# A change to a kernel

A Trainium2 kernel in raw Bass. Each change is traced through the code before it is run; then its result is given, and at the end why.

## The inputs

From the reference program:

~~~python
kernel_name = 'mk_xattn_ffn_d2_seqx_r4_5df01b'
~~~

The reference program's inputs, by name, type and shape:

~~~text
x: float32 [2, 1024, 256]
ctx_1024: float32 [2, 154, 256]
mask_SxS2_fk1: float32 [1024, 154]
L0_xattn_Wq: float32 [256, 256]
L0_xattn_bq: float32 [256]
L0_xattn_Wk: float32 [256, 256]
L0_xattn_bk: float32 [256]
L0_xattn_Wv: float32 [256, 256]
L0_xattn_bv: float32 [256]
L0_ffn_w_router: float32 [16, 256]
L0_ffn_gate_up_proj: float32 [16, 256, 1024]
L0_ffn_down_proj: float32 [16, 512, 256]
L0_ffn_w_gate: float32 [512, 256]
L0_ffn_w_up: float32 [512, 256]
L0_ffn_w_down: float32 [256, 512]
L1_xattn_fm_w: float32 [16, 16]
L1_xattn_fm_b: float32 [16]
L1_xattn_fc_w: float32 [256, 512]
L1_xattn_fc_b: float32 [256]
L1_ffn_centroids: float32 [64, 256]
L1_ffn_expert_biases: float32 [64]
L1_ffn_Ws_up: float32 [256, 128]
L1_ffn_Ws_down: float32 [128, 256]
L1_ffn_W_up: float32 [64, 256, 128]
L1_ffn_W_down: float32 [64, 128, 256]
~~~

## The kernel

This version passes the check below. Parts that the changes do not touch are left out, as marked.

~~~python
import math
from contextlib import ExitStack
import concourse.bass as bass
from concourse import mybir
F32 = mybir.dt.float32
F16 = mybir.dt.float16
I32 = mybir.dt.int32
U32 = mybir.dt.uint32
ALU = mybir.AluOpType
ACT = mybir.ActivationFunctionType
X_AXIS = mybir.AxisListType.X
P = 128
BANK = 512
LN_EPS = 1e-5
MASKED = -1000000000.0
def build(nc, x, ctxT, mask, WqT, bq, Wk, bk, Wv, bv, w_routerT, gate_up, down, w_gateT, w_upT, w_downT,
          fm_wT, fm_b, fc_wT, fc_b, centroidsT, expert_biases, Ws_up, Ws_down, W_up, W_down, out):
    TOK, D = x.shape
    NB, _, S2 = ctxT.shape
    NT = TOK // P
    TPB = NT // NB
    KC = D // P
    SL = S2 - P
    QS = float(D) ** -0.5
    E0, _, F2 = gate_up.shape
    F0 = F2 // 2
    FC0 = F0 // P
    E1, _, F1 = W_up.shape
    TOP1 = 8
    HD = fm_b.shape[0]
    NH = D // HD
    FD = 2 * HD
    HG = P // FD
    NG = NH // HG
    NX0 = 32
    NX1 = 192
    assert NX0 >= E0 - 1 + TOK // P and NX1 >= E1 - 1 + TOK * TOP1 // P
    RING = 8
    GROUPS0, GROUPS1 = NX0 // RING, NX1 // RING
    scaled0 = nc.dram_tensor("scaled0", [TOK, D], F32).ap()
    routed0 = nc.dram_tensor("routed0", [NX0 * P, D], F32).ap()
    XW = D + 2 * E1
    PAY = 4
# ... lines 44 to 53 stand in the diff
            return ctx.enter_context(nc.sbuf_tensor(name, shape, dt))
        sems = {}
        STEPS = {}
        for shared, names in (
            ("attention0_psum", ("xn1T_ps", "s0_ps", "p0T_ps", "attn0_ps")),
            ("ffn0_psum", ("lg0_ps", "gate0_ps", "rank0_ps", "up0_ps", "ffn0_ps")),
            ("attention0_sbuf", ("xn1T", "p0", "p0T")),
            ("ffn0_sbuf", ("sg0", "th0")),
            ("softmax0_steps", ("s0", "nm0", "rinv0")),
            ("norm2_steps", ("x1", "stats2", "mv2", "var2", "xn2")),
            ("router0_steps", ("lg0", "best0", "best_i0", "top0", "sel0", "sgd0", "score0", "xs0")),
            ("hidden0_steps", ("ha0", "h0")),
            ("counts0_steps", ("rank0", "sel_sum0")),
            ("projection1_psum", ("invT_ps", "fc_ps", "xn4T_ps", "lg1_ps", "ffn1_ps", "rank1_ps")),
            ("query1_psum", ("xn3T_ps", "qf_ps")),
            ("norm3_steps", ("x2", "stats3", "mv3", "var3", "xn3", "x2b")),
            ("norm4_steps", ("x3", "stats4", "mv4", "var4", "xn4")),
            ("router1_steps", ("hs1", "biased", "best1", "rep1", "sel1", "sig_d1", "place1", "sig1")),
            ("weights1_steps", ("w_exp1", "w_sig", "w_sel", "w_sum")),
            ("shares1_steps", ("w_sume", "w_inv")),
            ("keys1_steps", ("key1", "sel_sum1", "slots1", "slot1")),
# ... lines 75 to 81 stand in the diff
            for i, name in enumerate(names):
                STEPS[name] = (shared, i + 1, len(names))
        LATER = {}
        for k in range(RING):
            LATER[f"x1_in{k}"] = (f"rows_out{k}", 16 * GROUPS0)
        for i in range(4):
            LATER[f"sums_in{i}"] = (f"w0_in{i}", 32 * NX0 // 4)
        for i, (name, loads) in enumerate((("ctx_in", NB + 6), ("mask_in", 1), ("ffn0_in", 4), ("small1_in", 6))):
            LATER[f"sums_in{4 + i}"] = (name, 16 * loads)
        for k in range(RING):
            LATER[f"placed{k}"] = (f"rows_in{k}", 16 * GROUPS0)
        for name, before in (("x1T_ps", "x0T_ps"), ("x1T", "x0T"), ("up1_ps", "eg0_ps"), ("w_now", "sg0x"), ("h1T", "e0T"),
                             ("dn1_ps", "dn0"), ("y1_1", "y0")):
            LATER[name] = (before, NX0)
        def S(name):
            name = STEPS[name][0] if name in STEPS else name
            name = LATER[name][0] if name in LATER else name
            if name not in sems:
                sems[name] = ctx.enter_context(nc.semaphore(name))
            return sems[name]
        def nth(name, n):
            if name in LATER:
                return n + LATER[name][1]
            if name not in STEPS:
                return n
            _, step, steps = STEPS[name]
            return n * steps + (step - steps)
        def some(n):
            return not (isinstance(n, int) and n <= 0)
        X = sb("X", [P, NT, D])
# ... lines 112 to 124 left out
        var_eps = sb("var_eps", [P, 1])
        rstd = sb("rstd", [P, 1])
        stats4 = sb("stats4", [P, 6])
        mv4 = sb("mv4", [P, 2])
        var4 = sb("var4", [P, 1])
        rstd4 = sb("rstd4", [P, 1])
        small = sb("small", [P, 64])
        yg_odd = sb("yg_odd", [P, D])
        rank = sb("rank", [P, NT, E0])
        sel = sb("sel", [P, NT, E1], F16)
        weight = sb("weight", [P, NT, E1])
        sel_sum = sb("sel_sum", [P, E1], F16)
        tiles_of = sb("tiles_of", [P, 6])
        tiles16 = sb("tiles16", [P, 1 + P], F16)
        ended = sb("ended", [P, NX1], F16)
        base = sb("base", [P, E0])
        slots = sb("slots", [P, NT])
        slot_i = sb("slot_i", [P, NT], I32)
        tmp_i = sb("tmp_i", [P, NT], I32)
        slot_hi = sb("slot_hi", [P, NT])
        slot_lo = sb("slot_lo", [P, NT])
        token_of = sb("token_of", [P, NX0], I32)
        expert_of = sb("expert_of", [1, NX1], I32)
        key_l = sb("key_l", [2, P], F16)
        key_r = sb("key_r", [2, E1], F16)
        keys1 = sb("keys1", [P, E1])
        slots8 = sb("slots8", [P, TOP1])
        slot1 = sb("slot1", [P, NT * TOP1], I32)
        pos1 = sb("pos1", [1, NX1])
        expert_rep = sb("expert_rep", [E1, P])
# ... lines 155 to 163 stand in the diff
        log_scale = sb("log_scale", [P, 1])
        one_col = sb("one_col", [P, 1])
        den = sb("den", [P, 2, NH])
        inv = sb("inv", [P, NH])
        lg = sb("lg", [P, E1])
        lg2 = sb("lg2", [P, E1])
        best = sb("best", [P, 8])
        best_i = sb("best_i", [P, 8], U32)
        rsum = sb("rsum", [P, 1])
        rinv = sb("rinv", [P, 1])
        nm0 = sb("nm0", [P, 1])
        sg_e = sb("sg_e", [P, E1])
        sg_d = sb("sg_d", [P, E1])
        wsum = sb("wsum", [P, 2])
        nmax2 = sb("nmax2", [P, 2, HG])
        R = sb("R", [P, E1 * KC * P + E1 * D])
        Q = sb("Q", [P, 11264])
        def carver(region, at=0):
            where = [at]
            def take(*dims):
                n = 1
                for d in dims:
                    n *= d
                v = region[:, where[0]:where[0] + n]
                where[0] += n
                if len(dims) == 2:
                    v = v.rearrange("p (a b) -> p a b", a=dims[0])
                if len(dims) == 3:
                    v = v.rearrange("p (a b c) -> p a b c", a=dims[0], b=dims[1])
                if len(dims) == 4:
# ... lines 194 to 237 left out
        pay = q(PAY, XW)
        q = carver(Q)
        g1, y1 = q(RING, XW), q(RING, D)
        x1T, w_now, h1T = q(2, KC, P), q(2, KC, F1), q(4, P)
        active1, began1, row_at = q(NX1), q(NX1), q(NX1)
        sums1 = R[:, 0:SUMS * TOP1 * D].rearrange("p (n k d) -> p n k d", n=SUMS, k=TOP1)
        PS = ctx.enter_context(nc.psum_tensor("PS", [P, 8, BANK], F32))
        def bank(b):
            return PS[:, b, :]
# ... lines 247 to 257 left out
            body(0)
            with eng.Fori(1, groups - 1, 1) as n:
                body(n)
            body(groups - 1)
        def xn4(t):
            return pay[:, t % PAY, 0:D]
        def yg(u):
            return yg_odd[:, :] if u % 2 else yg_even
        def row(ap, t):
            return ap[:, bass.ts(t, 1), :].rearrange("p a d -> p (a d)")
        @block.sync
        def _(sp):
            for b in range(NB):
                sp.dma_start(cT[:, b], chunks(ctxT[b])).then_inc(S("ctx_in"), 16)
            for dst, src in ((wk, Wk), (wq, WqT), (wv, Wv)):
                sp.dma_start(dst, chunks(src)).then_inc(S("ctx_in"), 16)
            sp.dma_start(bkc, bk).then_inc(S("ctx_in"), 16)
            sp.dma_start(bqc, bq).then_inc(S("ctx_in"), 16)
            sp.dma_start(bvb, bv.partition_broadcast(P)).then_inc(S("ctx_in"), 16)
            sp.dma_start(msk, mask.rearrange("(t p) k -> p t k", p=P)).then_inc(S("mask_in"), 16)
            for dst, src in ((wr, w_routerT), (wg, w_gateT), (wu, w_upT), (wd, w_downT)):
                sp.dma_start(dst, chunks(src)).then_inc(S("ffn0_in"), 16)
            for dst, src in ((fcw, fc_wT), (wsu, Ws_up), (cen, centroidsT)):
                sp.dma_start(dst, chunks(src)).then_inc(S("small1_in"), 16)
            sp.dma_start(wsd, Ws_down).then_inc(S("small1_in"), 16)
            sp.dma_start(fcb, fc_b.partition_broadcast(P)).then_inc(S("small1_in"), 16)
            sp.dma_start(ebb, expert_biases.partition_broadcast(P)).then_inc(S("small1_in"), 16)
            sp.wait_ge(S("zeroed"), 1)
            for h in range(P // HD):
                dst = fm2[HD * h:HD * h + HD, h // HG, FD * (h % HG):FD * (h % HG) + HD]
# ... lines 288 to 294 stand in the diff
                at = slice(t * E1 // NT, (t + 1) * E1 // NT)
                sp.dma_start(queue1_pads[:, at], pads[:, :].unsqueeze(1).broadcast_to([P, E1 // NT, XW])).then_inc(S("pads_in"), 16)
            sp.wait_ge(S("expert_row"), 1)
            def load0(n, k):
                j = n * RING + k
                if some(j - WB + 1):
                    sp.wait_ge(S("dn0"), j - WB + 1)
                e = sp.value_load(expert_of[0:1, bass.ts(j, 1)], min_val=0, max_val=E0 - 1)
                gu, dn = expert_w[k % WB]
                sp.dma_start(gu, gate_up[bass.ts(e, 1), :, :].rearrange("a (c p) f -> p (a c) f", p=P)).then_inc(S(f"w0_in{k % WB}"), 16)
                sp.dma_start(dn, down[bass.ts(e, 1), :, :].rearrange("a (c p) f -> p (a c) f", p=P)).then_inc(S(f"w0_in{k % WB}"), 16)
            def out0(n, k):
                sp.wait_ge(S("y0"), n * RING + k + 1)
                sp.dma_start(routed0[bass.ts(n * RING + k, P), :], y0[:, k]).then_inc(S(f"rows_out{k}"), 16)
            def experts0(n):
                for k in range(RING):
                    load0(n, k)
                    if k >= WB:
                        out0(n, k - WB)
                    elif not (isinstance(n, int) and n == 0):
                        out0(n - 1, k + RING - WB)
            group_loop(sp, GROUPS0, experts0)
            for k in range(RING - WB, RING):
                out0(GROUPS0 - 1, k)
            sp.wait_ge(S("y0"), NX0)
            for k in range(RING):
                sp.wait_ge(S(f"rows_out{k}"), 16 * GROUPS0)
            sp.wait_ge(S("setup1_done"), 1)
            EB = 8
            for i in range(2):
                sp.wait_ge(S(f"yg{i}"), 16)
            for e in range(0, E1, EB):
                for c in range(KC):
                    sp.dma_start(w_up1[:, e:e + EB, c], W_up[e:e + EB, c * P:(c + 1) * P].rearrange("e p f -> p e f")).then_inc(S("w1_in"), 16)
            for e in range(0, E1, EB):
                if e == E1 - LATE:
                    sp.wait_ge(S("attention1_done"), 1)
                sp.dma_start(w_dn1[:, e:e + EB], W_down[e:e + EB].rearrange("e f d -> f e d")).then_inc(S("w1_in"), 16)
            for i in range(PAY):
                sp.wait_ge(S(f"queued{i}"), 16 * TOP1 * (NT // PAY))
            sp.wait_ge(S("pads_in"), 16 * NT)
            sp.wait_ge(S("row_of1"), nth("row_of1", 1))
            for j in range(NX1):
                if j % RING == 0:
                    _, at = nc.values_load_multi_w_load_instructions(row_of[0:1, j:j + RING], engines=(sp.engine,), min_val=0, max_val=E1 * QROWS - P,
                                                                     skip_runtime_bounds_check_because="the row names whole tiles of the regions alone")
                k = j % RING
                if j >= RING:
                    sp.wait_ge(S("x1T_ps"), nth("x1T_ps", j - RING + 1))
                    sp.wait_ge(S("w_col"), nth("w_col", j - RING + 1))
                sp.dma_start(g1[:, k, :], queue1[bass.ds(at[k], P), :]).then_inc(S(f"x1_in{k}"), 16)
            for k in range(RING):
                sp.wait_ge(S(f"placed{k}"), nth(f"placed{k}", 16 * (NX1 // RING)))
# ... lines 348 to 354 stand in the diff
            pe.matmul(bank(0)[0:E, 0:1], sel_sum[:, 0:E], ones16[:, 0:1], start=True, stop=True).then_inc(S("count_ps"), 1)
            pe.wait_ge(S("tiles"), 2 * (L + 1))
            pe.matmul(bank(1)[:, 0:E], tiles16[0:E, 1:1 + P], tri[0:E, 0:E], start=True, stop=True).then_inc(S("base_ps"), 1)
            pe.matmul(bank(2)[0:E, 0:1], triinc[0:E, 0:E], tiles16[0:E, 0:1], start=True, stop=True).then_inc(S("end_ps"), 1)
            pe.wait_ge(S("ended"), L + 1)
            pe.matmul(bank(3)[0:1, 0:NX], ones16[0:E, 0:1], ended[0:E, 0:NX], start=True, stop=True).then_inc(S("row_ps"), 1)
        def scalar_makes(k, L):
            return L == 1 and k % 2 == 1
        def route_vector(dve, key, one_lo, one_hi, E, NX, per, L):
            n = NT * per
            dve.wait_ge(S("count_ps"), nth("count_ps", L + 1))
            dve.tensor_copy(tiles_of[0:E, 0:1], bank(0)[0:E, 0:1]).then_inc(S("count"), 1)
            dve.wait_ge(S("count"), nth("count", L + 1))
            dve.tensor_scalar(small[0:E, 0:NT], step128[0:E, :], tiles_of[0:E, 0:1], 0.0, ALU.is_lt, ALU.add,
                              accum_out=tiles_of[0:E, 1:2]).then_inc(S("ntiles"), 1)
            dve.wait_ge(S("ntiles"), nth("ntiles", L + 1))
            dve.tensor_copy(tiles16[0:E, 0:1], tiles_of[0:E, 1:2]).then_inc(S("tiles"), 1)
            dve.tensor_scalar(tiles16[0:E, 1:1 + P], ones16[0:E, :], tiles_of[0:E, 1:2], None, ALU.mult).then_inc(S("tiles"), 1)
            dve.wait_ge(S("base_ps"), nth("base_ps", L + 1))
            dve.tensor_scalar(base[:, 0:E], bank(1)[:, 0:E], float(P), 1.0, ALU.mult, ALU.add).then_inc(S("base"), 1)
            dve.wait_ge(S("end_ps"), nth("end_ps", L + 1))
            dve.tensor_copy(tiles_of[0:E, 2:3], bank(2)[0:E, 0:1]).then_inc(S("end"), 1)
            dve.wait_ge(S("end"), nth("end", L + 1))
            dve.tensor_scalar(ended[0:E, 0:NX], iota16[0:E, 0:NX], tiles_of[0:E, 2:3], None, ALU.is_ge).then_inc(S("ended"), 1)
            dve.wait_ge(S("base"), L + 1)
            dve.tensor_tensor(key, rank[:, :, 0:E], base[:, 0:E].unsqueeze(1).broadcast_to([P, NT, E]), ALU.add).then_inc(S("key_all"), 1)
            dve.wait_ge(S("key_all"), nth("key_all", L + 1))
            dve.tensor_tensor(key, key, sel[:, :, 0:E], ALU.mult).then_inc(S("key"), 1)
            dve.wait_ge(S("key"), nth("key", L + 1))
            if per == 1:
# ... lines 385 to 397 left out
            dve.tensor_scalar(slot_lo[:, 0:n], slot_hi[:, 0:n], -float(P), -1.0, ALU.mult, ALU.add).then_inc(S("lo_"), 1)
# ... lines 399 to 401 left out
            def pair4(i, t=None):
                for k in range(4):
# ... lines 404 to 406 left out
                    if not scalar_makes(k, L):
                        dve.tensor_scalar(one_lo[:, k, :], iota16[:, 0:P], slot_lo[:, bass.ts(m, 1)], None, ALU.is_equal).then_inc(S("one_lo"), 1)
                    tok = token_id[:, bass.ts(m if t is None else t, 1)]
                    dve.tensor_scalar(one_hi[:, k, 0:NX], iota16[:, 0:NX], slot_hi[:, bass.ts(m, 1)], tok, ALU.is_equal, ALU.mult).then_inc(S("one_hi"), 1)
# ... lines 411 to 425 left out
        def _(pe):
# ... lines 427 to 582 left out
            pe.wait_ge(S("base"), 1)
# ... lines 584 to 795 left out
            def x1_T(j):
                k = j % RING
                pe.wait_ge(S(f"x1_in{k}"), nth(f"x1_in{k}", 16 * (j // RING + 1)))
                for c in range(KC):
                    i = pe.transpose(bank(j % 2)[:, c * P:(c + 1) * P], g1[:, k, c * P:(c + 1) * P], ident[:, :])
# ... lines 801 to 814 left out
            def down1(j, e):
# ... lines 816 to 818 left out
                pe.matmul(bank(6 + j % 2)[:, 0:D], h1T[:, j % 4, :], w_dn1[:, bass.ts(e, 1), :], start=True, stop=True).then_inc(S("dn1_ps"), 1)
# ... lines 820 to 834 left out
        def _(act):
# ... lines 836 to 841 left out
            for b in range(NB):
                for m in range(KC):
                    act.wait_ge(S("qk_ps"), KC * b + m + 1)
                    act.activation(qk[:, b, m, :], bank(4 + 2 * b + m)[:, 0:S2], ACT.Copy, scale=QS).then_inc(S("qk"), 1)
            for b in range(NB):
                act.wait_ge(S("bqk_ps"), b + 1)
                act.activation(bqk[0:1, b, :], bank(b)[0:1, 0:S2], ACT.Copy, scale=QS).then_inc(S("bqk"), 1)
            def xn1_T(u):
# ... lines 850 to 852 left out
                act.activation(xn1T.rearrange("p c n -> p (c n)"), bank(0)[:, 0:D], ACT.Copy).then_inc(S("xn1T"), 1)
# ... lines 854 to 860 left out
            def probs0_T(u):
# ... lines 862 to 864 left out
                act.activation(p0T.rearrange("p c n -> p (c n)"), bank(2)[:, 0:2 * P], ACT.Copy).then_inc(S("p0T"), 1)
            def xn2_T(u):
# ... lines 867 to 869 left out
                act.activation(xn2T.rearrange("p c n -> p (c n)"), bank(4)[:, 0:D], ACT.Copy).then_inc(S("xn2T"), 1)
            def score0(t):
# ... lines 872 to 874 left out
                act.activation(sg_e[:, 0:1], best[:, 0:1], ACT.Exp, scale=-1.0).then_inc(S("sg0"), 1)
            def gate0(t):
# ... lines 877 to 879 left out
                act.activation(th0, bank(5), ACT.Tanh, scale=0.5).then_inc(S("th0"), 1)
# ... lines 881 to 902 left out
            act.activation(fmc, bank(5)[:, 0:1], ACT.Copy).then_inc(S("fmc"), 1)
# ... lines 904 to 924 left out
            def x0_T(n, k):
# ... lines 926 to 929 left out
                act.activation(x0T[:, k % 2].rearrange("p c n -> p (c n)"), bank(4 + k % 2)[:, 0:D], ACT.Copy).then_inc(S("x0T"), 1)
# ... lines 931 to 945 left out
            def xn3_T(u):
# ... lines 947 to 949 left out
                act.activation(xn3T.rearrange("p c n -> p (c n)"), bank(5)[:, 0:D], ACT.Copy).then_inc(S("xn3T"), 1)
# ... lines 951 to 963 left out
            def probs1_T(t, g):
# ... lines 965 to 967 left out
                act.activation(leftT[0:SL * HG, g % 2], bank(5)[0:SL * HG, 0:P], ACT.Copy).then_inc(S("leftT"), 1)
            def xn4_T(t):
                act.wait_ge(S("xn4T_ps"), nth("xn4T_ps", t + 1))
                act.activation(xn4T.rearrange("p c n -> p (c n)"), bank(7)[:, 0:D], ACT.Copy).then_inc(S("xn4T"), 1)
            def oT_out(t):
# ... lines 973 to 975 left out
                act.activation(oT.rearrange("p g n -> p (g n)"), bank(6), ACT.Copy).then_inc(S("oT"), 1)
            def logits1(t):
# ... lines 978 to 980 left out
                act.activation(th1, bank(7)[:, E1:E1 + P], ACT.Tanh, scale=0.5).then_inc(S("th1"), 1)
                act.activation(row(weight, t), bank(7)[:, 0:E1], ACT.Exp, scale=-1.0).then_inc(S("aff"), 1)
# ... lines 983 to 997 left out
                if t >= 1:
                    xn4_T(t - 1)
                    logits1(t - 1)
                if t + 1 < NT:
                    probs1(t + 1, 1)
            for b in range(1, NB):
                key_exps(b)
                value_exps(b)
            xn3_T(0)
            features(0)
            for b in range(1, NB):
                left_exps(b)
            probs1(0, 0)
            probs1(0, 1)
            for t in range(NT):
                attention1(t)
            oT_out(NT - 1)
            xn4_T(NT - 1)
            logits1(NT - 1)
            def x1_T(j):
                act.wait_ge(S("x1T_ps"), nth("x1T_ps", j + 1))
                act.activation(x1T[:, j % 2].rearrange("p c n -> p (c n)"), bank(j % 2)[:, 0:D], ACT.Copy).then_inc(S("x1T"), 1)
            def silu1(j):
                act.wait_ge(S("up1_ps"), nth("up1_ps", j + 1))
                if j >= 4:
                    act.wait_ge(S("dn1_ps"), nth("dn1_ps", j - 3))
                act.activation(h1T[:, j % 4, :], bank(2 + j % 2)[:, 0:P], ACT.Silu).then_inc(S("h1T"), 1)
            def out_x1(j):
                k = j % RING
                act.wait_ge(S("dn1_ps"), nth("dn1_ps", j + 1))
# ... lines 1028 to 1034 stand in the diff
                if j < NX1:
                    silu1(j)
                if j + 2 < NX1:
                    x1_T(j + 2)
                if j >= 2 and j % 2 == 0:
                    out_x1(j - 2)
            for t in range(NT):
                act.wait_ge(S("final"), t + 1)
                act.dma_start(out_t[t], X[:, t, :]).then_inc(S("out_stored"), 16)
        @block.vector
        def _(dve):
            dve.memset(ones16[:, :], 1.0).then_inc(S("dve_const"), 1)
            dve.memset(ones_row[:, :], 1.0).then_inc(S("dve_const"), 1)
            dve.memset(neg_half[:, :], -0.5).then_inc(S("neg_half"), 1)
            dve.memset(fm2, 0.0).then_inc(S("zeroed"), 1)
            dve.memset(pads[:, :], 0.0).then_inc(S("pads_made"), 1)
            dve.memset(p0, 0.0).then_inc(S("dve_const"), 1)
            dve.memset(v0[:, :, 1, :], 0.0).then_inc(S("dve_const"), 1)
            dve.memset(sel_sum[:, :], 0.0).then_inc(S("dve_const"), 1)
            def stats1(i):
                dve.wait_ge(S("x_in"), 16 if i == 0 else 64)
                part = range(NT // 4 * i, NT // 4 * (i + 1))
                for t in part:
                    dve.bn_stats(weight[:, t, 0:6], X[:, t, :]).then_inc(S("stats1"), 1)
                for t in part:
                    dve.wait_ge(S("stats1"), t + 1)
                    dve.bn_aggr(mv_all[:, t, :], weight[:, t, 0:6]).then_inc(S("mv1"), 1)
                dve.wait_ge(S("mv1"), part[-1] + 1)
                dve.tensor_scalar(rstd_all[:, part[0]:part[-1] + 1], mv_all[:, part[0]:part[-1] + 1, 1], LN_EPS, None, ALU.add).then_inc(S("var1"), 1)
            dve.wait_ge(S("dve_const"), 5)
# ... lines 1065 to 1071 left out
            def norm1(u):
                if some(u):
                    dve.wait_ge(S("xn1T_ps"), nth("xn1T_ps", u))
                dve.tensor_scalar(xn1, row(X, u), row(mv_all, u)[:, 0:1], rstd_all[:, bass.ts(u, 1)], ALU.subtract, ALU.mult).then_inc(S("xn1"), 1)
            def softmax0(u, m):
# ... lines 1077 to 1079 left out
                dve.scalar_tensor_tensor(s0, row(msk, m), MASKED, bank(1)[:, 0:S2], ALU.mult, ALU.add).then_inc(S("s0"), 1)
                dve.wait_ge(S("s0"), nth("s0", u + 1))
                dve.tensor_reduce(nm0[:, :], s0, X_AXIS, ALU.max, negate=True).then_inc(S("nm0"), 1)
            def residual1(u):
# ... lines 1084 to 1087 left out
                dve.scalar_tensor_tensor(row(X, u), bank(3)[:, 0:D], rinv[:, :], row(X, u), ALU.mult, ALU.add).then_inc(S("x1"), 1)
# ... lines 1089 to 1098 left out
            def norm_apply(t, name, dst):
                dve.wait_ge(S("rstd" + name), t + 1)
                dve.tensor_scalar(dst, row(X, t), mv[:, 0:1], rstd[:, :], ALU.subtract, ALU.mult).then_inc(S("xn" + name), 1)
# ... lines 1102 to 1105 left out
            def router0(t):
# ... lines 1107 to 1129 left out
                dve.tensor_scalar(xs0, xn2, sg_d[:, 1:2], None, ALU.mult).then_inc(S("xs0"), 1)
# ... lines 1131 to 1134 left out
            def gated0(t):
                dve.wait_ge(S("th0"), nth("th0", t + 1))
                dve.scalar_tensor_tensor(a0, th0, 1.0, bank(5), ALU.add, ALU.mult).then_inc(S("ha0"), 1)
            def hidden0(t):
# ... lines 1139 to 1142 left out
                dve.scalar_tensor_tensor(h0.rearrange("p c n -> p (c n)"), a0, 0.5, bank(6), ALU.mult, ALU.mult).then_inc(S("h0"), 1)
# ... lines 1144 to 1190 left out
            for a in range(2):
                i = dve.tensor_scalar(fmv[:, a, :, 1, :], fmv[:, a, :, 0, :], -1.0, None, ALU.mult)
            fmrv = fmr[0:1, :].rearrange("p (h s e) -> p h s e", s=2, e=HD)
            dve.tensor_scalar(fmrv[:, :, 1, :], fmrv[:, :, 1, :], -1.0, None, ALU.mult).then_inc(S("fm_row"), 1)
# ... lines 1195 to 1199 left out
            def own_left(b):
                dve.wait_ge(S("vl"), b + 1)
                dve.wait_ge(S("head_of"), 1)
                for h in range(HG):
                    own = vl[0:SL * HG, b, :, :].rearrange("p (g h) v -> p g h v", h=HG)[:, :, h, :]
                    dve.tensor_scalar(own, own, head_of[0:SL * HG, h:h + 1], None, ALU.mult).then_inc(S("vl_own"), 1)
            own_left(0)
            def hidden_x0(n, k):
# ... lines 1208 to 1213 left out
                dve.tensor_tensor(e0T[:, p].rearrange("p c n -> p (c n)"), sg0[:, p], bank(2 + p), ALU.mult).then_inc(S("e0T"), 1)
# ... lines 1215 to 1257 left out
            def heads(t):
# ... lines 1259 to 1262 left out
                dve.tensor_tensor(ofT.rearrange("p g n -> p (g n)"), oT.rearrange("p g n -> p (g n)"), bank(7), ALU.mult).then_inc(S("of"), 1)
# ... lines 1264 to 1275 left out
            def norm4(t):
                if t >= PAY:
                    dve.wait_ge(S(f"queued{t % PAY}"), 16 * TOP1 * (t // PAY))
                dve.wait_ge(S("rstd4"), t + 1)
                dve.tensor_scalar(xn4(t), row(X, t), mv4[:, 0:1], rstd4[:, :], ALU.subtract, ALU.mult).then_inc(S("xn4"), 1)
            def router1(t):
# ... lines 1282 to 1286 left out
                dve.scalar_tensor_tensor(hs1T, th1, 1.0, bank(7)[:, E1:E1 + P], ALU.add, ALU.mult).then_inc(S("hs1"), 1)
# ... lines 1288 to 1301 left out
                dve.tensor_tensor_scan(pay[:, s, D + E1:XW].bitcast(I32), row(sel, t), row(sel, t), place0[:, t:t + 1], ALU.add, ALU.max).then_inc(S("place1"), 1)
                dve.wait_ge(S("sig_d1"), nth("sig_d1", t + 1))
                dve.reciprocal(pay[:, s, D:D + E1], pay[:, s, D:D + E1]).then_inc(S("sig1"), 1)
            def back_end1(t):
                dve.wait_ge(S("rank1_ps"), nth("rank1_ps", t + 1))
                dve.scalar_tensor_tensor(row(X, t), bank(7)[:, 0:D], 0.5, row(X, t), ALU.mult, ALU.add).then_inc(S("x3s"), 1)
                if some(t):
                    dve.wait_ge(S("slots1"), nth("slots1", t))
                dve.tensor_tensor(keys1[:, :], bank(7)[:, D:D + E1], row(sel, t), ALU.mult).then_inc(S("key1"), 1)
            def slots_of(t):
# ... lines 1312 to 1315 left out
                dve.tensor_scalar(slot1[:, t * TOP1:(t + 1) * TOP1], slots8[:, :], -1.0, None, ALU.add).then_inc(S("slot1"), 1)
# ... lines 1317 to 1384 left out
            step("start1")
            dve.tensor_scalar(began1[0:E1, :], iota16[0:E1, :], start, None, ALU.is_ge).then_inc(S("began1"), 1)
            step("began1")
            dve.scalar_tensor_tensor(active1[0:E1, :], iota16[0:E1, :], bank(1)[0:E1, 0:1], began1[0:E1, :], ALU.is_lt, ALU.mult).then_inc(S("active1"), 1)
            dve.tensor_tensor(origin, region0[:, :], count, ALU.add).then_inc(S("origin1"), 1)
            step("origin1")
            dve.scalar_tensor_tensor(first, bank(1)[0:E1, 0:1], -float(P), origin, ALU.mult, ALU.add).then_inc(S("first1"), 1)
            step("first1")
            dve.tensor_scalar(shift, first, FAR + P, None, ALU.add).then_inc(S("shift1"), 1)
            step("row1_ps")
            dve.tensor_tensor(row_at[0:1, :], bank(0)[0:1, 0:NX1], pos1[:, :], ALU.add).then_inc(S("row1"), 1)
            step("row1")
            dve.tensor_scalar(row_of[:, :], row_at[0:1, :], 0.0, None, ALU.max).then_inc(S("row_of1"), 1)
            dve.tensor_copy(expert_of[:, :], bank(2)[0:1, 0:NX1]).then_inc(S("expert_of1"), 1)
            step("expert_of1")
            def weight_sum(t):
                dve.tensor_scalar(row(weight, t), row(weight, t), 1.0, None, ALU.add).then_inc(S("w_exp1"), 1)
                dve.wait_ge(S("w_exp1"), nth("w_exp1", t + 1))
                dve.reciprocal(row(weight, t), row(weight, t)).then_inc(S("w_sig"), 1)
                dve.wait_ge(S("w_sig"), nth("w_sig", t + 1))
                dve.tensor_tensor(row(weight, t), row(weight, t), row(sel, t), ALU.mult).then_inc(S("w_sel"), 1)
                dve.wait_ge(S("w_sel"), nth("w_sel", t + 1))
                dve.tensor_reduce(rstd_all[:, t:t + 1], row(weight, t), X_AXIS, ALU.add).then_inc(S("w_sum"), 1)
            def shares():
                dve.wait_ge(S("w_sum"), nth("w_sum", NT))
                dve.tensor_scalar(rstd_all[:, :], rstd_all[:, :], 1e-8, None, ALU.add).then_inc(S("w_sume"), 1)
                dve.wait_ge(S("w_sume"), nth("w_sume", 1))
                dve.reciprocal(rstd_all[:, :], rstd_all[:, :]).then_inc(S("w_inv"), 1)
            def places(j, e):
                k, a = j % RING, j % AHEAD
# ... lines 1415 to 1422 stand in the diff
                dve.tensor_copy(w_now[:, j % 2].rearrange("p c f -> p (c f)"),
                                w_up1[:, bass.ts(e, 1)].rearrange("p o c f -> p (o c f)")).then_inc(S("w_now"), 1)
            def out_x1(j):
                k = j % RING
                dve.wait_ge(S("dn1_ps"), nth("dn1_ps", j + 1))
# ... lines 1428 to 1434 stand in the diff
                return list(e)
            dve.wait_ge(S("w1_in"), 16 * (E1 // 8) * (KC + 1))
            e = experts(0)
            weights_up(0, e[0])
            for j in range(NX1 + 3):
                if j < NX1:
                    places(j, e[j % RING])
                    if j % RING == RING - 1 and j + 1 < NX1:
                        e = experts(j + 1)
                if j + 1 < NX1:
                    weights_up(j + 1, e[(j + 1) % RING])
                if j >= 3 and j % 2 == 0:
                    out_x1(j - 3)
                if j % 10 == 9 and j // 10 < NT:
                    weight_sum(j // 10)
            shares()
            dve.wait_ge(S("w_inv"), nth("w_inv", 1))
            for t in range(NT):
                dve.wait_ge(S(f"sums_in{t % SUMS}"), nth(f"sums_in{t % SUMS}", 16 * (t // SUMS + 1)))
                part = sums1[:, t % SUMS]
                for i, k in enumerate((TOP1 // 2, TOP1 // 4, TOP1 // 8)):
                    dve.tensor_tensor(part[:, 0:k], part[:, 0:k], part[:, k:2 * k], ALU.add).then_inc(S("summed"), 1)
                    dve.wait_ge(S("summed"), 3 * t + i + 1)
# ... lines 1458 to 1463 stand in the diff
            pool.memset(head_at, 0.0).then_inc(S("pool_const"), 1)
            pool.wait_ge(S("pool_const"), 4)
            pool.affine_select(out=head_at, in_=head_at, compare_op=ALU.not_equal, fill=1.0, base=0, pattern=[[-1, HG], [-HG, SL]], channel_multiplier=1).then_inc(S("pool_const"), 1)
            pool.affine_select(out=ident[:, :], in_=ident[:, :], compare_op=ALU.not_equal, fill=1.0, base=0, pattern=[[-1, P]], channel_multiplier=1).then_inc(S("pool_const"), 1)
            pool.affine_select(out=tri[:, :], in_=tri[:, :], compare_op=ALU.is_ge, fill=1.0, base=0, pattern=[[-1, P]], channel_multiplier=1).then_inc(S("pool_const"), 1)
            pool.affine_select(out=triinc[:, :], in_=triinc[:, :], compare_op=ALU.is_gt, fill=1.0, base=0, pattern=[[-1, P]], channel_multiplier=1).then_inc(S("pool_const"), 1)
            pool.iota(iota16[:, :], pattern=[[1, NX1]], base=0, channel_multiplier=0, allow_small_or_imprecise_dtypes=True).then_inc(S("pool_const"), 1)
            pool.iota(step128[:, :], pattern=[[P, NT]], base=0, channel_multiplier=0, allow_small_or_imprecise_dtypes=True).then_inc(S("pool_const"), 1)
            pool.iota(token_id[:, :], pattern=[[P, NT]], base=0, channel_multiplier=1, allow_small_or_imprecise_dtypes=True).then_inc(S("pool_const"), 1)
            pool.wait_ge(S("pool_const"), 11)
            pool.sem_inc(S("consts"), 1)
# ... lines 1475 to 1488 stand in the diff
            pool.wait_ge(S("neg_half"), 1)
            pool.memset(kbd, 0.0).then_inc(S("setup1_zeroed"), 1)
            def power1(i):
                part = slice(NT // 4 * i, NT // 4 * (i + 1))
                pool.wait_ge(S("var1"), i + 1)
                pool.tensor_tensor(out=rstd_all[:, part], in0=rstd_all[:, part], in1=neg_half[:, part], op=ALU.pow).then_inc(S("rstd1"), 1)
            def power(name, t):
                pool.wait_ge(S("var" + name), nth("var" + name, t + 1))
                pool.tensor_tensor(out=rstd[:, :], in0=var_eps[:, :], in1=neg_half[:, 0:1], op=ALU.pow).then_inc(S("rstd" + name), 1)
            def power4(t):
                pool.wait_ge(S("var4"), nth("var4", t + 1))
                pool.tensor_tensor(out=rstd4[:, :], in0=var4[:, :], in1=neg_half[:, 0:1], op=ALU.pow).then_inc(S("rstd4"), 1)
            power1(0)
            power1(1)
            power("2", 0)
            power1(2)
            power1(3)
            with pool.Fori(1, NT, 1) as t:
                power("2", t)
            def gathers(i, L, src, dst, before):
                for s in range(2):
                    n = i * 2 + s
                    for k in range(RING):
                        if some(n * 16 + 16 * (before - 1)):
                            pool.wait_ge(S(f"rows_in{k}"), n * 16 + 16 * (before - 1))
                    pool.tensor_copy(idx8[:, s, :], token_of[:, bass.ts(n, RING)]).then_inc(S(f"idx{L}"), 1)
                    pool.wait_ge(S(f"idx{L}"), n + 1)
                    for k in range(RING):
                        if some(n * RING + k - RING + 1):
                            pool.wait_ge(S(f"x{L}T_ps"), n * RING + k - RING + 1)
                        pool.sem_inc(S("waited_pool"), 1)
                        pool.indirect_dma_start(out=dst[:, k, :], out_offset=None, in_=src,
                                                in_offset=bass.IndirectOffsetOnAxis(ap=idx8[:, s, k:k + 1], axis=0)).then_inc(S(f"rows_in{k}"), 16)
# ... lines 1522 to 1528 left out
            def gather_y0(u):
                if u >= 2:
                    pool.wait_ge(S("x2"), nth("x2", u - 1))
                pool.indirect_dma_start(out=yg(u), out_offset=None, in_=routed0, in_offset=bass.IndirectOffsetOnAxis(ap=slot_i[:, u:u + 1], axis=0)).then_inc(S(f"yg{u % 2}"), 16)
            def queue_rows(t, at, count):
                pool.wait_ge(S("slot1"), nth("slot1", t + 1))
                pool.wait_ge(S("sig1"), nth("sig1", t + 1))
                for k in range(at, at + count):
                    pool.indirect_dma_start(out=queue1, out_offset=bass.IndirectOffsetOnAxis(ap=slot1[:, t * TOP1 + k:t * TOP1 + k + 1], axis=0),
                                            in_=pay[:, t % PAY, :], in_offset=None).then_inc(S(f"queued{t % PAY}"), 16)
            gather_y0(0)
            gather_y0(1)
            power("3", 0)
            gather_y0(2)
            power("3", 1)
            gather_y0(3)
            def widen(t):
                pool.wait_ge(S("inv"), t + 1)
                if t:
                    pool.wait_ge(S("invT_ps"), nth("invT_ps", t))
                pool.tensor_copy(inv_wide, inv[:, :].unsqueeze(2).broadcast_to([P, NH, FD])).then_inc(S("inv_wide"), 1)
            for t in range(NT + 3):
                if 1 <= t <= NT:
                    widen(t - 1)
                if t >= 3:
                    queue_rows(t - 3, TOP1 // 2, TOP1 // 2)
                if 2 <= t < NT + 2:
                    queue_rows(t - 2, 0, 1)
                if t + 2 < NT:
                    power("3", t + 2)
                if t + 4 < NT:
                    gather_y0(t + 4)
                if 2 <= t < NT + 2:
                    queue_rows(t - 2, 1, 2)
                if 1 <= t <= NT:
                    power4(t - 1)
                if 2 <= t < NT + 2:
                    queue_rows(t - 2, 3, TOP1 // 2 - 3)
# ... lines 1567 to 1574 stand in the diff
    a = {k: np.asarray(v) for k, v in inputs.items()}
    named = {
        "x": a["x"].reshape(-1, a["x"].shape[-1]),
        "ctxT": a["ctx_1024"].transpose(0, 2, 1),
        "mask": a["mask_SxS2_fk1"],
        "WqT": a["L0_xattn_Wq"].T, "bq": a["L0_xattn_bq"].reshape(-1, P).T,
        "Wk": a["L0_xattn_Wk"], "bk": a["L0_xattn_bk"].reshape(-1, P).T,
        "Wv": a["L0_xattn_Wv"], "bv": a["L0_xattn_bv"],
        "w_routerT": a["L0_ffn_w_router"].T,
        "gate_up": a["L0_ffn_gate_up_proj"], "down": a["L0_ffn_down_proj"],
        "w_gateT": a["L0_ffn_w_gate"].T, "w_upT": a["L0_ffn_w_up"].T, "w_downT": a["L0_ffn_w_down"].T,
        "fm_wT": a["L1_xattn_fm_w"].T, "fm_b": a["L1_xattn_fm_b"],
        "fc_wT": a["L1_xattn_fc_w"].T, "fc_b": a["L1_xattn_fc_b"],
        "centroidsT": a["L1_ffn_centroids"].T, "expert_biases": a["L1_ffn_expert_biases"],
        "Ws_up": a["L1_ffn_Ws_up"], "Ws_down": a["L1_ffn_Ws_down"],
        "W_up": a["L1_ffn_W_up"], "W_down": a["L1_ffn_W_down"],
    }
    return {k: np.ascontiguousarray(v) for k, v in named.items()}
def kernel(**inputs):
    import concourse.bacc as bacc
    from concourse.bass_utils import run_bass_kernel_spmd as run
    nc = bacc.Bacc("TRN2", target_bir_lowering=False, num_devices=1)
    arrays, args = {}, {}
    for name, a in _layout(inputs).items():
        arrays[f"in_{name}"] = a
        args[name] = nc.dram_tensor(f"in_{name}", a.shape, mybir.dt.from_np(a.dtype), kind="ExternalInput").ap()
    result = nc.dram_tensor("out_x", [_OUT[0][0] * _OUT[0][1], _OUT[0][2]], F32, kind="ExternalOutput").ap()
    build(nc, **args, out=result)
    r = run(nc, [arrays], core_ids=[0])
    return r.results[0]["out_x"].reshape(_OUT[0])
~~~

## The check

Each version is built for the chip and then run in the instruction-level simulator with its race detector on. The run must end, and the outputs must be finite and agree with the reference within bounds. A version can fail by a data race, a semaphore race, a deadlock, NaN or inf, wrong values, a read of memory that it has not written, or a refusal by the build. The simulator fills memory that was never written with NaN and refuses most reads of bytes that still belong to an earlier tile.

## Change 1, to the kernel above

~~~diff
--- before.py
+++ after.py
@@ -44,10 +44,11 @@
     SUMS = 8
     QROWS = P + TOK
     FAR = float(1 << 15)
-    DUMPS = RING * P
+    FIRST = TOP1
+    NOWHERE = 1 << 20
     AHEAD = 16
     queue1 = nc.dram_tensor("queue1", [E1 * QROWS, XW], F32).ap()
-    routed1 = nc.dram_tensor("routed1", [DUMPS + TOK * TOP1, D], F32).ap()
+    routed1 = nc.dram_tensor("routed1", [FIRST + TOK * TOP1, D], F32).ap()
     ctx = ExitStack()
     with ctx:
         def sb(name, shape, dt=F32):
@@ -75,7 +76,6 @@
             ("places1_psum", ("count1_ps", "end1_ps", "expert1_ps", "row1_ps")),
             ("places1_steps", ("count1", "ntiles1", "tiles1", "start1", "began1", "active1", "origin1", "first1", "shift1",
                                "row1", "row_of1", "expert_of1")),
-            ("gates1_steps", ("idx_y", "w_col")),
             ("route_psum", ("count_ps", "base_ps", "end_ps", "row_ps")),
             ("route_steps", ("count", "ntiles", "end", "key_all", "key", "slot_i", "hi_i", "hi", "lo_", "lo")),
         ):
@@ -155,9 +155,7 @@
         region0 = sb("region0", [E1, 1])
         place0 = sb("place0", [P, NT])
         row_of = sb("row_of", [1, NX1], I32)
-        w_col = sb("w_col", [P, AHEAD])
-        idx_y = sb("idx_y", [P, AHEAD], I32)
-        dump_at = sb("dump_at", [P, RING])
+        gate_place = sb("gate_place", [P, AHEAD, 2])
         pads = sb("pads", [P, XW])
         idx8 = sb("idx8", [P, 2, RING], I32)
         head_of = sb("head_of", [P, HG])
@@ -288,7 +286,7 @@
                 sp.dma_start(dst, fm_wT).then_inc(S("fm_in"), 16)
                 sp.dma_start(fmr[0:1, HD * h:HD * h + HD], fm_b.rearrange("(a e) -> a e", a=1)).then_inc(S("fm_in"), 16)
             queue1_pads = queue1.rearrange("(e r) d -> r e d", e=E1)[0:P]
-            sp.wait_ge(S("pads_made"), 1)
+            sp.wait_ge(S("pads_made"), 2)
             for t in range(NT):
                 sp.wait_ge(S("xs0"), nth("xs0", t + 1))
                 sp.dma_start(scaled0[t * P:(t + 1) * P, :], xs0).then_inc(S("xs0_stored"), 16)
@@ -348,7 +346,7 @@
             for t in range(NT):
                 if t >= SUMS:
                     sp.wait_ge(S("final"), t - SUMS + 1)
-                sp.dma_start(sums1[:, t % SUMS], routed1[DUMPS + t * P * TOP1:DUMPS + (t + 1) * P * TOP1, :].rearrange("(p k) d -> p k d", k=TOP1)).then_inc(S(f"sums_in{t % SUMS}"), 16)
+                sp.dma_start(sums1[:, t % SUMS], routed1[FIRST + t * P * TOP1:FIRST + (t + 1) * P * TOP1, :].rearrange("(p k) d -> p k d", k=TOP1)).then_inc(S(f"sums_in{t % SUMS}"), 16)
             sp.wait_ge(S("out_stored"), 16 * NT)
         def route_counts(pe, E, NX, L):
             pe.wait_ge(S("sel_total"), L + 1)
@@ -1028,7 +1026,7 @@
                 act.wait_ge(S("w_col"), nth("w_col", j + 1))
                 if j >= RING:
                     act.wait_ge(S(f"placed{k}"), nth(f"placed{k}", 16 * (j // RING)))
-                act.activation(y1[:, k], bank(6 + j % 2)[:, 0:D], ACT.Copy, scale=w_col[:, j % AHEAD:j % AHEAD + 1]).then_inc(S("y1_0"), 1)
+                act.activation(y1[:, k], bank(6 + j % 2)[:, 0:D], ACT.Copy, scale=gate_place[:, j % AHEAD, 0:1]).then_inc(S("y1_0"), 1)
             x1_T(0)
             x1_T(1)
             for j in range(NX1 + 2):
@@ -1415,8 +1413,8 @@
                 dve.wait_ge(S(f"x1_in{k}"), nth(f"x1_in{k}", 16 * (j // RING + 1)))
                 if j >= AHEAD:
                     dve.wait_ge(S(f"placed{k}"), nth(f"placed{k}", 16 * (j // RING - 1)))
-                dve.tensor_scalar(idx_y[:, a:a + 1], g1[:, k, bass.ds(e + (D + E1), 1)].bitcast(I32), dump_at[:, k:k + 1], None, ALU.max).then_inc(S("idx_y"), 1)
-                dve.tensor_copy(w_col[:, a:a + 1], g1[:, k, bass.ds(e + D, 1)]).then_inc(S("w_col"), 1)
+                both = g1[:, k, D:XW].rearrange("p (two e) -> p e two", two=2)[:, bass.ds(e, 1), :]
+                dve.tensor_copy(gate_place[:, a, :], both.rearrange("p o two -> p (o two)")).then_inc(S("w_col"), 1)
             def weights_up(j, e):
                 if j >= 2:
                     dve.wait_ge(S("up1_ps"), nth("up1_ps", j - 1))
@@ -1428,7 +1426,7 @@
                 if j >= RING:
                     dve.wait_ge(S(f"placed{k}"), nth(f"placed{k}", 16 * (j // RING)))
                 dve.wait_ge(S("w_col"), nth("w_col", j + 1))
-                dve.tensor_scalar(y1[:, k], bank(6 + j % 2)[:, 0:D], w_col[:, j % AHEAD:j % AHEAD + 1], None, ALU.mult).then_inc(S("y1_1"), 1)
+                dve.tensor_scalar(y1[:, k], bank(6 + j % 2)[:, 0:D], gate_place[:, j % AHEAD, 0:1], None, ALU.mult).then_inc(S("y1_1"), 1)
             def experts(at):
                 _, e = nc.values_load_multi_w_load_instructions(expert_of[0:1, at:at + RING], engines=(dve.engine,), min_val=0, max_val=E1 - 1,
                                                                 skip_runtime_bounds_check_because="the row names experts alone")
@@ -1458,6 +1456,8 @@
                 dve.scalar_tensor_tensor(X[:, t, :], part[:, 0], rstd_all[:, t:t + 1], X[:, t, :], ALU.mult, ALU.add).then_inc(S("final"), 1)
         @block.gpsimd
         def _(pool):
+            pool.wait_ge(S("pads_made"), 1)
+            pool.iota(pads[:, D + E1:XW].bitcast(I32), pattern=[[0, E1]], base=NOWHERE, channel_multiplier=0).then_inc(S("pads_made"), 1)
             pool.memset(ident[:, :], 0.0).then_inc(S("pool_const"), 1)
             pool.memset(tri[:, :], 0.0).then_inc(S("pool_const"), 1)
             pool.memset(triinc[:, :], 0.0).then_inc(S("pool_const"), 1)
@@ -1475,14 +1475,13 @@
             pool.memset(key_l[:, :], float(P + 1)).then_inc(S("keys_const"), 1)
             pool.memset(key_r[:, :], 1.0).then_inc(S("keys_const"), 1)
             pool.iota(pos1[:, :], pattern=[[P, NX1]], base=-int(FAR), channel_multiplier=0, allow_small_or_imprecise_dtypes=True).then_inc(S("pool_const1"), 1)
-            pool.iota(dump_at[:, :], pattern=[[P, RING]], base=0, channel_multiplier=1, allow_small_or_imprecise_dtypes=True).then_inc(S("pool_const1"), 1)
-            pool.iota(place0[:, :], pattern=[[P * TOP1, NT]], base=DUMPS - 1, channel_multiplier=TOP1, allow_small_or_imprecise_dtypes=True).then_inc(S("pool_const1"), 1)
+            pool.iota(place0[:, :], pattern=[[P * TOP1, NT]], base=FIRST - 1, channel_multiplier=TOP1, allow_small_or_imprecise_dtypes=True).then_inc(S("pool_const1"), 1)
             pool.iota(expert_rep[:, :], pattern=[[0, P]], base=0, channel_multiplier=1, allow_small_or_imprecise_dtypes=True).then_inc(S("pool_const1"), 1)
             pool.iota(region0[:, :], pattern=[[0, 1]], base=0, channel_multiplier=QROWS, allow_small_or_imprecise_dtypes=True).then_inc(S("pool_const1"), 1)
             pool.wait_ge(S("keys_const"), 2)
             pool.memset(key_l[0:1, :], float(QROWS)).then_inc(S("pool_const1"), 1)
             pool.iota(key_r[0:1, :], pattern=[[1, E1]], base=0, channel_multiplier=0, allow_small_or_imprecise_dtypes=True).then_inc(S("pool_const1"), 1)
-            pool.wait_ge(S("pool_const1"), 7)
+            pool.wait_ge(S("pool_const1"), 6)
             pool.sem_inc(S("consts1"), 1)
             pool.memset(one_col[:, :], 1.0).then_inc(S("log_scale"), 1)
             pool.memset(log_scale[:, :], math.log(QS)).then_inc(S("log_scale"), 1)
@@ -1567,8 +1566,8 @@
             for j in range(NX1):
                 k, a = j % RING, j % AHEAD
                 pool.wait_ge(S(f"y1_{j % 2}"), nth(f"y1_{j % 2}", j // 2 + 1))
-                pool.indirect_dma_start(out=routed1, out_offset=bass.IndirectOffsetOnAxis(ap=idx_y[:, a:a + 1], axis=0),
-                                        in_=y1[:, k], in_offset=None).then_inc(S(f"placed{k}"), 16)
+                pool.indirect_dma_start(out=routed1, out_offset=bass.IndirectOffsetOnAxis(ap=gate_place[:, a, 1:2].bitcast(I32), axis=0),
+                                        in_=y1[:, k], in_offset=None, bounds_check=FIRST + TOK * TOP1 - 1, oob_is_err=False).then_inc(S(f"placed{k}"), 16)
 _OUT = ((2, 1024, 256), "float32")
 def _layout(inputs):
     import numpy as np
~~~

### Trace

1. Hunks in order.
   - Constants: `DUMPS` (1024) goes; `FIRST` = 8 and `NOWHERE` = 1048576 come; `routed1` shrinks to `FIRST + TOK*TOP1` rows.
   - Step table: the pair `("idx_y", "w_col")` goes, so `w_col` becomes a semaphore of its own.
   - SBUF: `w_col`, `idx_y`, `dump_at` go (64+64+32 bytes a partition); `gate_place` [P,16,2] comes (128 bytes).
   - SP: waits for `pads_made` 2; the `sums1` load is offset by `FIRST`.
   - Act and vector `out_x1`: the scale is read from `gate_place[..., 0:1]`.
   - Vector `places`: one two-element copy replaces two instructions.
   - Pool: waits `pads_made` 1, writes an iota into the place columns of `pads`; `dump_at` iota goes, `place0` base is 7, `pool_const1` wait is 6.
   - Pool scatter: offset from `gate_place`, with `bounds_check` and `oob_is_err=False`.

2. Pads. `dve.memset(pads[:, :], 0.0).then_inc(S("pads_made"), 1)` comes after three other memsets and `fm2`, with no wait before it. Pool's first instruction waits for 1, so its iota overwrites columns D+E1 to XW only after the zeros have landed, then raises the count to 2. SP waits for 2 before storing `pads` into `queue1`. Can the Pool wait be met by its own increment? That increment follows the wait, so only the vector one meets it. No cycle: vector depends on nothing of Pool's before that memset. The iota's output is int32 through `bitcast`, pattern step 0 with E1 elements, as many as the slice holds; 2^20 is exact even through fp32.

3. Pool counts. Remaining `pool_const1` increments: `pos1`, `place0`, `expert_rep`, `region0`, `key_l` row 0, `key_r` row 0. That is six, matching `wait_ge(S("pool_const1"), 6)`.

4. Place values. `place0` gives FIRST-1+8·token, and the scan adds the running count of `sel`, clamped below by `sel`. Token 0's first chosen expert gets 7+1 = 8 = FIRST, its eighth 15. With TOK = 2048, the last token's eighth gets 7+16376+8 = 16391. The tensor has 8+16384 = 16392 rows, so 16391 is its last. An unchosen expert's column is at least 7, but a row is read only for the expert whose queue holds it. SP reads rows `FIRST + t*1024` onward, up to 16392 at t = 15: each is written by exactly one scatter given eight choices a token. Rows 0 to 7 are neither written nor read.

5. Pad rows. The pads fill the first P rows of each region, and inactive tiles read row 0 because `row_of` is the maximum with 0. All their E1 place columns hold 2^20, whatever `e` the inactive tile has. The bound is 16391, so these rows are out of bounds and are dropped without error under `oob_is_err=False`. Does dropping lose needed data? No: formerly they went to dump rows that the sums load skipped. Is a byte offset overflow possible? 2^20·1024 = 2^30, inside int32.

6. The new operand. `g1[:, k, D:XW]` is [P, 2·E1]; the rearrange gives [P, E1, 2] with steps 1 and E1; `ds(e,1)` gives [P,1,2]; the merge "p (o two)" must give [P,2] with step E1. The pair is gate D+e and place D+E1+e, the same addresses that the removed lines read. Is the merge legal? The merged dimension o has one element, so the result is expressible as one step; other merges printed here are of contiguous dims, so how the builder treats a one-element dim with another step is not shown. This stays a small risk. The output `gate_place[:, a, :]` is [P,2] contiguous, and dims stay inside the partition.

7. Are int bits safe in an fp32-to-fp32 `tensor_copy`? Values 8 to 16391 and 2^20 are all below 2^23, so they are fp32 subnormals, never NaN patterns. The Trainium skill, on DVE scalar operands and raw-bit mode, treats the ALU's fp32 add as linear over subnormal bit patterns, which means they are kept rather than flushed. For the plain copy it does not state this outright; a copy with equal dtypes does no arithmetic that would change the value. Some doubt remains.

8. `w_col` counts. One increment per j, and `nth` now returns n.
   - j = 0: copy raises it to 1; Act waits `j+1` = 1 before reading column 0.
   - j = 1: vector's own `out_x1` waits 2.
   - j = 8: SP waits w_col 1 and `x1T_ps` before reloading `g1` slot 0, so both readers of tile 0 have finished.
   - j = 191: total 192; the last waits ask for 192 at most.
   The former offsets were pairs, and all printed users go through `nth`, so they follow. No printed line waits on `idx_y` any more. All increments are by vector instructions, in order.

9. The place as offset. Pool waits for `y1_{j%2}` at j//2+1. Even j: Act produced y1 after `w_col` reached j+1. Odd j: vector did likewise. The same copy writes gate and place, so the place is complete before Pool issues. Parity agrees: Act calls `out_x1(j-2)` at even j, vector `out_x1(j-3)` at even j.

10. Reuse of `gate_place` slot a. j = 16: `placed0` must reach 16·1 over its base, which is scatter 0's completion; that scatter read the slot last, and its y1 writer had already read column 0. j = 191: slot 15, waits `placed7` for 16·22, scatter 175, which is 191-16. Full multiples of 16 are awaited, and scatter j+8 is issued only after `y1` slot k was freed by scatter j, so no two scatters share a semaphore in flight.

11. Scatter operands. `gate_place[:, a, 1:2].bitcast(I32)` is [P,1] int32, element aligned. Pad indices repeat but are dropped; kept indices are unique within a DMA, which the Trainium skill's DMA page demands. Scales `gate_place[:, a, 0:1]` are [P,1] fp32 pointers, legal beside the PSUM input.

12. Leftovers. Among printed lines no `DUMPS`, `dump_at`, `idx_y` or old `w_col` tile survives. SBUF use falls by 32 bytes. Unprinted lines are declared untouched and are not judged.

13. Weighing. No ordering, count or index fault was found. The riskiest access is the two-element gate and place copy, whose integer half travels as a subnormal fp32 through a one-element merge; its reuse is closed by the `placed{k}` wait at `j // RING - 1`. The version is expected to pass, with a refusal of the merge or a mishandled place as the remaining doubts.

Verdict before the run: it passes the check (chance of passing: 82 in 100).

### Result

The version passed the check. It also gave the right result on a Trainium2 chip.

## Why change 1 passed

A near version produced NaN or inf:

~~~text
NonfiniteError: routed1 has 256 nan elements, 0.09765625%
~~~

From that version to this one:

~~~diff
--- before.py
+++ after.py
@@ -45,8 +45,9 @@
     QROWS = P + TOK
     FAR = float(1 << 15)
+    FIRST = TOP1
     NOWHERE = 1 << 20
     AHEAD = 16
     queue1 = nc.dram_tensor("queue1", [E1 * QROWS, XW], F32).ap()
-    routed1 = nc.dram_tensor("routed1", [TOK * TOP1, D], F32).ap()
+    routed1 = nc.dram_tensor("routed1", [FIRST + TOK * TOP1, D], F32).ap()
     ctx = ExitStack()
     with ctx:
@@ -346,5 +347,5 @@
                 if t >= SUMS:
                     sp.wait_ge(S("final"), t - SUMS + 1)
-                sp.dma_start(sums1[:, t % SUMS], routed1[t * P * TOP1:(t + 1) * P * TOP1, :].rearrange("(p k) d -> p k d", k=TOP1)).then_inc(S(f"sums_in{t % SUMS}"), 16)
+                sp.dma_start(sums1[:, t % SUMS], routed1[FIRST + t * P * TOP1:FIRST + (t + 1) * P * TOP1, :].rearrange("(p k) d -> p k d", k=TOP1)).then_inc(S(f"sums_in{t % SUMS}"), 16)
             sp.wait_ge(S("out_stored"), 16 * NT)
         def route_counts(pe, E, NX, L):
@@ -1475,5 +1476,5 @@
             pool.memset(key_r[:, :], 1.0).then_inc(S("keys_const"), 1)
             pool.iota(pos1[:, :], pattern=[[P, NX1]], base=-int(FAR), channel_multiplier=0, allow_small_or_imprecise_dtypes=True).then_inc(S("pool_const1"), 1)
-            pool.iota(place0[:, :], pattern=[[P * TOP1, NT]], base=-1, channel_multiplier=TOP1, allow_small_or_imprecise_dtypes=True).then_inc(S("pool_const1"), 1)
+            pool.iota(place0[:, :], pattern=[[P * TOP1, NT]], base=FIRST - 1, channel_multiplier=TOP1, allow_small_or_imprecise_dtypes=True).then_inc(S("pool_const1"), 1)
             pool.iota(expert_rep[:, :], pattern=[[0, P]], base=0, channel_multiplier=1, allow_small_or_imprecise_dtypes=True).then_inc(S("pool_const1"), 1)
             pool.iota(region0[:, :], pattern=[[0, 1]], base=0, channel_multiplier=QROWS, allow_small_or_imprecise_dtypes=True).then_inc(S("pool_const1"), 1)
@@ -1567,5 +1568,5 @@
                 pool.wait_ge(S(f"y1_{j % 2}"), nth(f"y1_{j % 2}", j // 2 + 1))
                 pool.indirect_dma_start(out=routed1, out_offset=bass.IndirectOffsetOnAxis(ap=gate_place[:, a, 1:2].bitcast(I32), axis=0),
-                                        in_=y1[:, k], in_offset=None, bounds_check=TOK * TOP1 - 1, oob_is_err=False).then_inc(S(f"placed{k}"), 16)
+                                        in_=y1[:, k], in_offset=None, bounds_check=FIRST + TOK * TOP1 - 1, oob_is_err=False).then_inc(S(f"placed{k}"), 16)
 _OUT = ((2, 1024, 256), "float32")
 def _layout(inputs):
~~~

The delicate point is the line `dve.tensor_tensor_scan(pay[:, s, D + E1:XW].bitcast(I32), row(sel, t), row(sel, t), place0[:, t:t + 1], ALU.add, ALU.max)`. Read as (state + `sel`) max `sel`, it clamps each running place at `sel`. `base=FIRST - 1` starts token 0 at 7, so the clamp changes nothing: its eight places are 8 to 15, and the load from `FIRST` reads those rows.

The near version had `base=-1` and read from row 0. For token 0 an unchosen expert gives max(-1 + 0, 0) = 0. If expert 0 is chosen, max(-1 + 1, 1) = 1. Either way the first choice lands at 1, so the places are 1 to 8 and row 0 is never written. Token 1 starts at 7, unaffected by the clamp, so row 8 would be scattered twice.

The message fits: 256 NaN elements are one row of D, and 0.09765625% of 262144 is 256. That total is P·TOP1·D = 1024·256, one `sums1` load, likely the first. The rule comes from the code: a start below zero does not survive this clamp. NaN for unwritten memory comes from the check. The old kernel started at `DUMPS - 1` = 1023.

The trace in hindsight. Step 4 decided it: it carried "clamped below by `sel`" into the count and found 8, 15 and 16391, which recount correctly. It did not say that a start of -1 would lose row 0, so the purpose of `FIRST` went unnamed, and the riskiest access was placed at the copy.



Step 6 left the one-element merge open and step 7 the integer bits through an fp32 copy; the pass in the simulator and the right result on the chip settle both for these inputs. Step 4's eight choices a token and step 5's layout of rows within tiles rest partly on left-out lines.

To carry over. When a change moves the starting value of a scan that also takes a maximum, run the first token by hand with its first element chosen and not chosen, and check that the lowest row read is written.
